# A change to a kernel

A Trainium2 kernel in raw Bass. Each change is traced through the code before it is run; then its result is given, and at the end why.

## The inputs

The reference program's inputs, by name, type and shape:

~~~text
x: float32 [2, 128, 64, 64]
L0_conv_g1: float32 [128]
L0_conv_be1: float32 [128]
L0_conv_g2: float32 [128]
L0_conv_be2: float32 [128]
L0_conv_g3: float32 [128]
L0_conv_be3: float32 [128]
L0_conv_g4: float32 [128]
L0_conv_be4: float32 [128]
L0_conv_qkv_w: float32 [384, 128]
L0_conv_qkv_b: float32 [384]
L0_conv_rpb: float32 [4, 13, 13]
L0_conv_proj_w: float32 [128, 128]
L0_conv_proj_b: float32 [128]
L0_conv_w1: float32 [128, 128]
L0_conv_bl1: float32 [128]
L0_conv_w2: float32 [128, 128]
L0_conv_bl2: float32 [128]
L0_conv_w3: float32 [128, 128]
L0_conv_bl3: float32 [128]
L1_attn_W: float32 [384, 128]
L1_attn_b: float32 [384]
L1_ffn_router_w: float32 [128, 8]
L1_ffn_router_b: float32 [8]
L1_ffn_expert_w: float32 [8, 128, 128]
L1_ffn_expert_b: float32 [8, 128]
~~~

## The kernel

This version passes the check below. Parts that the changes do not touch are left out, as marked.

~~~python
from contextlib import ExitStack
import numpy as np
import concourse.bass as bass
from concourse import mybir
F32 = mybir.dt.float32
BF16 = mybir.dt.bfloat16
ALU = mybir.AluOpType
ACT = mybir.ActivationFunctionType
AX_X = mybir.AxisListType.X
B, C, H, W = 2, 128, 64, 64
TOK = H * W
HEADS, DH, K = 4, 32, 7
GROUPS = 32
NE = 8
# ... lines 15 to 18 left out
NK = KR * KC
# ... lines 20 to 24 left out
CHK = CHR * KC
# ... lines 26 to 30 left out
NQ = QR * QC
BLK = 512
BROWS = BLK // W
NBLK = B * TOK // BLK
T = BLK // P
FAR = -1.0e30
VEC = ["g1", "be1", "g2", "be2", "g3", "be3", "g4", "be4", "bq", "bk", "bv", "bp", "bl1", "bl3", "lbq", "lbk"]
VI = {n: i for i, n in enumerate(VEC)}
# ... lines 39 to 42 left out
def exists(j):
    return not isinstance(j, int) or 0 <= j < NBLK // 2
def wait(eng, sem, value):
    if isinstance(value, int) and value <= 0:
# ... lines 47 to 50 left out
def build(nc, x, kept, prep, rows, rpb, laT, expw, rw, rb, expb, out):
    ctx = ExitStack()
    with ctx:
# ... lines 54 to 56 left out
        def ps(stack, name, shape=(P, 512), dt=F32):
            return stack.enter_context(nc.psum_tensor(name, list(shape), dt))
# ... lines 59 to 79 left out
        EW = sb(ctx, "EW", [P, NE * P])
        RW = sb(ctx, "RW", [P, NE])
        RB = sb(ctx, "RB", [P, NE])
        EBX = sb(ctx, "EBX", [T * NE, T, P])
        rank = sb(ctx, "rank", [P, T, NE])
# ... lines 85 to 99 left out
        with ExitStack() as mem:
# ... lines 101 to 119 left out
            rslot = sb(mem, "rslot", [P, B, BLK])
# ... lines 121 to 125 left out
            yn = sb(mem, "yn", [P, B, BLK])
            TA = [ps(mem, f"TA{i}") for i in range(4)]
            TB = [ps(mem, f"TB{i}") for i in range(B)]
# ... lines 129 to 152 left out
            def over_quads(eng, steps, first, last, end):
                for k in range(first):
                    steps(2 * k)
                with eng.Fori(first, last) as k:
                    steps(2 * k)
                for k in range(last, end):
                    steps(2 * k)
            @block.sync
            def _(sp):
# ... lines 162 to 173 left out
                for cc, c0 in enumerate((0, QC, W - QC)):
# ... lines 175 to 180 left out
                for rc, r0 in enumerate((0, QR, H - QR)):
# ... lines 182 to 191 left out
            def _(pool):
# ... lines 193 to 233 left out
                for e in range(NE):
                    nc.gpsimd.memset(rank[:, :, e:e + 1], float(NE - e)).then_inc(preset, 1)
            @block.scalar
            def _(act):
# ... lines 238 to 240 left out
                nc.scalar.activation(bhi[:, 0], brow[:], ACT.Copy).then_inc(split_done, 1)
                act.wait_ge(rest_done, 1)
                nc.scalar.activation(bhi[:, 1], bres[:, 0], ACT.Copy).then_inc(split_done, 1)
                act.wait_ge(split_done, 2)
                for part in range(2):
                    nc.scalar.activation(bias3[32 * part:32 * part + 1, :, :], bhi[:, part], ACT.Copy).then_inc(split_done, 1)
                act.wait_ge(rest_done, 2)
                nc.scalar.activation(bias3[64:65, :, :], bres[:, 1], ACT.Copy).then_inc(split_done, 1)
                def normalise(i, par, d):
                    j, b = shift(i, par + d)
                    if exists(j):
                        m = B * j + b
                        wait(act, r_turned, m - 1)
                        nc.scalar.activation(rslot[:, b, :], X[:, b, bass.ds(j * BLK, BLK)], ACT.Identity,
# ... lines 255 to 265 left out
                def store_y(i, par):
                    j, b = shift(i, par - 3)
                    if exists(j):
                        m = B * j + b
                        wait(act, y_turned, m + 1)
                        nc.scalar.activation(Y[:, b, bass.ds(j * BROWS + PADT, BROWS), R:R + W],
                                             TB[b][:].rearrange("p (r c) -> p r c", c=W), ACT.Copy).then_inc(y_stored, 1)
# ... lines 273 to 393 left out
            def _(pe):
                mm = nc.tensor.matmul
# ... lines 396 to 398 left out
                mm(wq_be, wqkv_in[:, 0, :], v("be1"), start=True, stop=True)
                mm(wk_be, wqkv_in[:, 1, :], v("be1"), start=True, stop=True)
                mm(wv_be, wqkv_in[:, 2, :], v("be1"), start=True, stop=True)
                mm(w1_be, w123_in[:, 0, :], v("be2"), start=True, stop=True)
                mm(w3_be, w123_in[:, 2, :], v("be4"), start=True, stop=True).then_inc(prep_cols, 1)
                pe.wait_ge(w_scaled, 2)
                mm(w1c_ps, center, w1g[:], start=True, stop=True)
                mm(w3c_ps, center, w3g[:], start=True, stop=True).then_inc(prep_mat, 1)
                pe.wait_ge(cols_done, 5)
                mm(wp_bv, WP, bvc[:], start=True, stop=True).then_inc(prep_bv, 1)
                pe.wait_ge(w1c_done, 2)
                mm(wpz_ps, wp_in, w1c[:], start=True, stop=True).then_inc(prep_mat, 1)
                pe.wait_ge(bpc_done, 1)
                rp = row_ps.rearrange("p (k c) -> p k c", k=3)
                mm(rp[:, 0, :], bvc[:], WP, start=True, stop=True)
                mm(rp[:, 1, :], bpc[:], w1c[:], start=True, stop=True)
                mm(rp[:, 2, :], v("be3"), w123_in[:, 1, :], start=True, stop=True).then_inc(prep_rows, 1)
                pe.wait_ge(gn_mom, 2)
                pe.wait_ge(rows_done, 3)
                mm(gsum, groupavg, mom[:].rearrange("p b s -> p (b s)"), start=True, stop=True).then_inc(gn_avg, 1)
# ... lines 419 to 421 left out
                def turn_r(i, par):
                    j, b = shift(i, par)
                    if exists(j):
# ... lines 425 to 428 left out
                        for t in range(T):
                            ins = nc.tensor.transpose(TA[par][:, t * P:(t + 1) * P], rslot[:, b, t * P:(t + 1) * P], ident)
                        ins.then_inc(r_turned, 1)
                def turn_y(i, par):
                    j, b = shift(i, par - 2)
                    if exists(j):
# ... lines 435 to 438 left out
                        for t in range(T):
                            ins = nc.tensor.transpose(TB[b][:, t * P:(t + 1) * P], yn[:, b, t * P:(t + 1) * P], ident)
                        ins.then_inc(y_turned, 1)
                def keys(i, par):
                    j, b = shift(i, par - 4)
                    if exists(j):
# ... lines 445 to 447 left out
                        mm(KP[b][:], WK[:], Y[:, b, bass.ds(j * BROWS + PADT, BROWS), R:R + W],
# ... lines 449 to 455 left out
        with ExitStack() as mem:
            ystrip = sb(mem, "ystrip", [P, B, YH, KC])
            tcur = sb(mem, "tcur", [P, B, 3, NK])
            V = sb(mem, "V", [CHK, B, NCH, P])
# ... lines 460 to 468 left out
            SP = [ps(mem, f"SP{i}") for i in range(2)]
            PP = [ps(mem, f"PP{i}") for i in range(2)]
            OP = [ps(mem, f"OP{i}") for i in range(2)]
            QV = [ps(mem, f"QV{i}") for i in range(2)]
            VG = 3
            VBANK = (1, 1, 0)
# ... lines 475 to 494 left out
            def _(sp):
                sp.dma_start(LW[:], laT).then_inc(lw_in, 16)
                sp.dma_start(EW[:], expw).then_inc(lw_in, 16)
                sp.dma_start(RW[:], rw).then_inc(lw_in, 16)
                sp.dma_start(RB[:], rb.broadcast_to([P, NE])).then_inc(lw_in, 16)
                sp.wait_ge(ebx_zero, 1)
                for t in range(T):
                    sp.dma_start(EBX[t * NE:(t + 1) * NE, t, :], expb).then_inc(ebx_in, 16)
            @block.gpsimd
            def _(pool):
                nc.gpsimd.memset(FR[:], 0.0).then_inc(frames_zero, 1)
                def table(i, par, d, rc):
                    s, b, m = strip_at(i, par, d)
                    if exists(s):
                        cls = (s > 0) + (s > STRIPS - 2) if isinstance(s, int) else (s + 7) // 8 + (s + 1) // 8
# ... lines 510 to 583 left out
            def _(act):
                def store_v(i, par, d, group):
                    s, b, m = strip_at(i, par, d)
                    if exists(s):
                        wait(act, qv_made, 4 * m + 2 + group)
                        wait(act, pv_done, PAIRS * (m - 1))
                        nc.scalar.activation(V[:, b, VG * group:VG * group + VG, :],
                                             QV[VBANK[group]][0:CHK, 0:VG * P].rearrange("p (c n) -> p c n", c=VG),
                                             ACT.Copy).then_inc(v_ready, 1)
                def exps(i, par, p, d):
                    s, b, m, pp, g = pair_at(i, par, p, d)
                    if exists(s):
# ... lines 596 to 598 left out
                        for t in range(2):
                            nc.scalar.activation(E[:, pp % 2, t, :], S[:, pp % 2, t, :], ACT.Exp,
                                                 bias=smin[:, pp % 2, t:t + 1], scale=-1.0,
                                                 accum_out=esum[:, pp % 2, t:t + 1]).then_inc(exp_done, 1)
                def store_pt(i, par, p, d):
                    s, b, m, pp, g = pair_at(i, par, p, d)
                    if exists(s):
                        wait(act, p_turned, g + 1)
                        wait(act, pv_done, g - 1)
                        nc.scalar.activation(PT[:, pp % 2].rearrange("p c t n -> p (c t n)"), PP[pp % 2][0:CHK, :],
                                             ACT.Copy).then_inc(pt_ready, 1)
                def store_attn(i, par, d):
                    s, b, m = strip_at(i, par, d)
                    if exists(s):
                        wait(act, pv_done, PAIRS * (m + 1))
                        wait(act, strip_ready, m + 3 if not isinstance(m, int) else min(m + 3, NSTRIP))
                        nc.scalar.activation(Y[:, b, PADT:PADT + H, bass.ds(s * QC + R, QC)],
                                             OP[b][:].rearrange("p (r c) -> p r c", c=QC), ACT.Copy).then_inc(attn_stored, 1)
# ... lines 617 to 632 left out
            def _(pe):
                mm = nc.tensor.matmul
                def queries(i, par, d):
                    s, b, m = strip_at(i, par, d)
                    if exists(s):
                        wait(pe, strip_ready, m + 1)
                        wait(pe, v_ready, 3 * m)
                        mm(QV[0][:], WQ[:], ystrip[:, b, PADT:PADT + H, R:R + QC], start=True, stop=True).then_inc(qv_made, 1)
                def values(i, par, d, group):
                    s, b, m = strip_at(i, par, d)
                    if exists(s):
# ... lines 644 to 647 left out
                        for c in range(VG):
                            ch = VG * group + c
                            ins = mm(QV[VBANK[group]][0:CHK, c * P:(c + 1) * P],
                                     ystrip[:, b, CHR * ch:CHR * (ch + 1), :].rearrange("p r c -> p (r c)"), WV[:],
                                     start=True, stop=True)
                        ins.then_inc(qv_made, 1)
                def scores(i, par, p, d):
                    s, b, m, pp, g = pair_at(i, par, p, d)
                    if exists(s):
                        wait(pe, q_ready, HEADS * (m + 1))
                        wait(pe, scored, 2 * (g - 1))
                        for t in range(2):
                            tile = 2 * pp + t
                            ins = mm(SP[pp % 2][:, t * NK:(t + 1) * NK],
                                     Q[:, b, tile].rearrange("p h q -> p (h q)"),
                                     KEY[:, b, QR * tile:QR * tile + KR, bass.ds(s * QC, KC)], start=True, stop=True)
                        ins.then_inc(s_made, 1)
                def turn(i, par, p, d):
                    s, b, m, pp, g = pair_at(i, par, p, d)
                    if exists(s):
                        wait(pe, normed, g + 1)
                        wait(pe, pt_ready, g - 1)
                        for c in range(2):
                            for t in range(2):
                                at = (2 * c + t) * P
                                ins = nc.tensor.transpose(PP[pp % 2][0:CHK, at:at + P],
                                                          FR[:, pp % 2, (2 * t + c) * CHK:(2 * t + c + 1) * CHK], ident)
                        ins.then_inc(p_turned, 1)
                def weigh(i, par, p, d):
                    s, b, m, pp, g = pair_at(i, par, p, d)
                    if exists(s):
# ... lines 679 to 682 left out
                        for h in range(HEADS):
                            hs = slice(h * DH, (h + 1) * DH)
                            for c in range(2):
                                ins = mm(OP[b][hs, 2 * NQ * pp:2 * NQ * (pp + 1)], V[:, b, pp + c, hs],
                                         PT[:, pp % 2, c, :, hs], start=c == 0, stop=c == 1, tile_position=(0, h * DH))
                        ins.then_inc(pv_done, 1)
# ... lines 689 to 706 left out
        with ExitStack() as mem:
            per = {}
            def counter(name, n=1):
                s = sem(name)
                per[name] = (s, n)
                return s
            def done(eng, name, m, n=None):
                s, each = per[name]
                m = min(m, NBLK - 1) if isinstance(m, int) else m
                wait(eng, s, each * m + (each if n is None else n))
            def two(name, shape=(BLK,)):
                return sb(mem, name, [P, B, *shape])
            def one(name):
                return sb(mem, name, [P, 1, BLK])[:].broadcast_to([P, B, BLK])
# ... lines 721 to 726 left out
            den, rden = two("den", (T,)), two("rden", (T,))
            td, osum = one("td"), one("osum")
            tdT, base, acc, oT = (two(n) for n in ("tdT", "base", "acc", "oT"))
            prod = sb(mem, "prod", [P, 2, 4, P])
            half = sb(mem, "half", [P, 2, 2, P])
            psum4 = two("psum4")
            gate = two("gate", (T, NE))
            gateT = sb(mem, "gateT", [T * NE, B, P])
            lg, is1, w1_, first, lg2, is2, w2_, second, ga, gb = (
                two(n, (T, NE)) for n in ("lg", "is1", "wt1", "first", "lg2", "is2", "wt2", "second", "ga", "gb"))
            top1, best1, top2, best2, gap, e2, dn, g1, g2 = (
                two(n, (T,)) for n in ("top1", "best1", "top2", "best2", "gap", "e2", "dn", "gt1", "gt2"))
# ... lines 739 to 746 left out
            M = [ps(mem, f"M{i}") for i in range(2)]
# ... lines 748 to 750 left out
            for name, n in dict(a_copied=1, r_made=1, x_made=1, rt_made=1, rT_ready=1, z1_made=1, xt_made=1, x1_ready=T, x1b_ready=1,
                                xn_ready=T, xn_turned=1, xnT_ready=1, z2_made=1, u_ready=1, u_turned=1, uT_ready=1,
                                z3_made=1, t0_ready=T, p_made=1, tn_ready=T, tn_turned=1, tnT_ready=1, q_made=1,
                                k_made3=1, v_made=1, e_ready=4, v_stored=1, f_ready=2, k_turned=1, kt_ready=1,
                                a_made=1, a_masked=1, num_made=T, state_made=T, state_ready=T, den_ready=2, rden_ready=1,
                                t1_ready=T, td_ready=T, td_turned=1, tdT_ready=1, logits_made=1, gated=1, e2_ready=1,
                                gate_steps=18, g_turned=1, gT_ready=1, eb_made=1, moe_made=2 * T, prods=4 * T, sums=2 * T,
                                chain=4 * T, base_ready=1, osum_ready=1, o_turned=1, oT_ready=1).items():
# ... lines 759 to 766 left out
            inc = lambda ins, name: ins.then_inc(per[name][0], 1)
            tile = lambda t: slice(t * P, (t + 1) * P)
            NPAIR = NBLK // B
            LAG = dict(pre=0, a=1, b=2, e=3, c=4, g=5, d=6, h=7, o=8)
            PEEL = 5
            def over_blocks(eng, steps):
                for i in range(PEEL):
                    steps(i)
                with eng.Fori(PEEL, NPAIR) as i:
                    steps(i)
                for i in range(NPAIR, NPAIR + LAG["o"] // 2):
                    steps(i)
# ... lines 779 to 784 stand in the diff
                def steps(i):
                    for par in range(2):
                        if s := stream(i, par, "o"):
                            j, b, m = s
                            done(sp, "oT_ready", m)
                            sp.dma_start(out[b][:, bass.ds(j * BLK, BLK)], oT[:, b, :]).then_inc(stored[b], 16)
                over_blocks(sp, steps)
                for b in range(B):
                    sp.wait_ge(stored[b], 16 * NPAIR)
            @block.gpsimd
            def _(pool):
                tt = nc.gpsimd.tensor_tensor
                def rstd(k, s, readers):
                    if s:
# ... lines 799 to 801 left out
                        inc(tt(ve[k][:, b, :], mvs[k][:, b, :, 1], eps[:], ALU.add), f"ve{k}")
                        if k in nb:
                            done(pool, f"nb{k}", m - 2)
                            inc(tt(nm[k][:, b, :], mvs[k][:, b, :, 0], minus[:], ALU.mult), f"ve{k}")
                        done(pool, f"ve{k}", m, 1)
                        done(pool, readers, m - 2)
                        inc(tt(rs[k][:, b, :], ve[k][:, b, :], halfneg[:], ALU.pow), f"rs{k}")
                        if k in nb:
                            done(pool, f"rs{k}", m)
                            done(pool, f"ve{k}", m)
                            inc(tt(nb[k][:, b, :], nm[k][:, b, :], rs[k][:, b, :], ALU.mult), f"nb{k}")
                def sums(s, t):
                    if s:
                        j, b, m = s
                        done(pool, "prods", m, 4 * t + 4)
                        inc(tt(half[:, t % 2], prod[:, t % 2, 0:2, :], prod[:, t % 2, 2:4, :], ALU.add), "sums")
                        done(pool, "sums", m, 2 * t + 1)
                        done(pool, "osum_ready", m - 2)
                        inc(tt(psum4[:, b, tile(t)], half[:, t % 2, 0, :], half[:, t % 2, 1, :], ALU.add), "sums")
                def steps(i):
                    for par in range(2):
                        pre, a, b_, e, c, g, d, h, o = (stream(i, par, n) for n in LAG)
                        rstd(3, b_, "xn_ready")
                        rstd(4, e, "t0_ready")
                        rstd(6, g, "td_ready")
# ... lines 827 to 829 left out
                        if b_:
                            j, b, m = b_
                            done(pool, "xt_made", m - 1)
                            inc(tt(xslot[:, b, :], X[:, b, bass.ds(j * BLK, BLK)], b3[:].broadcast_to([P, BLK]), ALU.add),
# ... lines 834 to 837 left out
                        if h:
                            j, b, m = h
                            done(pool, "chain", m)
                            done(pool, "sums", m)
                            done(pool, "o_turned", m - 1)
                            inc(tt(osum[:, b, :], acc[:, b, :], psum4[:, b, :], ALU.add), "osum_ready")
# ... lines 844 to 846 left out
            def _(act):
                copy = lambda dst, src: nc.scalar.activation(dst, src, ACT.Copy)
                def apply(k, s, dst, src, name, reader, tiles=range(T)):
                    if s:
                        j, b, m = s
                        done(act, f"nb{k}", m)
                        done(act, reader, m - 1)
                        for t in tiles:
                            inc(nc.scalar.activation(dst[:, b, tile(t)], src[:, b, tile(t)], ACT.Identity,
                                                     bias=nb[k][:, b, t:t + 1], scale=rs[k][:, b, t:t + 1]), name)
                def evacuate(s, dst, src, made, name, reader, depth=1):
                    if s:
                        j, b, m = s
# ... lines 860 to 866 stand in the diff
                        done(act, "moe_made", m, 2 * t + 1)
                        if t >= 2:
                            done(act, "sums", m, 2 * (t - 2) + 1)
# ... lines 870 to 876 stand in the diff
                        j, b, m = s
                        bias = vec[:, VI[bias]:VI[bias] + 1]
                        done(act, made, m)
# ... lines 880 to 885 stand in the diff
                        for t in tiles:
                            done(act, "state_made", m, t + 1)
                            done(act, "num_made", m, t)
                            inc(copy(state[:, b, (t + 1) % 2, :], SPS[:, b * (P + 1):(b + 1) * (P + 1)]), "state_ready")
                def steps(i):
# ... lines 891 to 901 stand in the diff
                        apply(5, c, tn, t0, "tn_ready", "tn_turned", (0, 1))
                        if e:
                            j, b, m = e
                            done(act, "z2_made", m)
                            done(act, "u_turned", m - 1)
                            done(act, "stats4", m - 1)
                            inc(nc.scalar.activation(u[:, b, :], G[2][:], ACT.Relu), "u_ready")
                        if h:
                            j, b, m = h
                            done(act, "g_turned", m)
                            done(act, "eb_made", m - 2)
                            inc(copy(gateT[:, b, :], M[1][0:T * NE, 0:P]), "gT_ready")
                        if o:
                            j, b, m = o
                            done(act, "o_turned", m)
                            wait(act, stored[b], 16 * j)
# ... lines 918 to 940 stand in the diff
            def _(dve):
                tt, stt, ts = nc.vector.tensor_tensor, nc.vector.scalar_tensor_tensor, nc.vector.tensor_scalar
                def stats(k, s, src, made, between=lambda: None):
                    if s:
                        j, b, m = s
                        done(dve, made, m)
                        done(dve, f"mv{k}", m - 2)
                        for t in range(T):
                            inc(nc.vector.bn_stats(bn[k][:, b, t, :], src(b, t)), f"stats{k}")
                            between()
                        done(dve, f"nb{k}" if k in nb else f"rs{k}", m - 2)
                        done(dve, f"stats{k}", m)
# ... lines 953 to 959 stand in the diff
                        done(dve, "gated", m)
                        done(dve, "base_ready", m)
                        done(dve, "osum_ready", m - 2)
                    for e in range(4):
# ... lines 964 to 973 stand in the diff
                    wide = lambda v: v[:, b, :].unsqueeze(2).broadcast_to([P, T, NE])
                    def pick(n, logits, top, same, weight, best, chosen):
                        if n == 0:
                            return nc.vector.tensor_reduce(top[:, b, :], logits[:, b], AX_X, ALU.max)
                        if n == 1:
                            return tt(same[:, b], logits[:, b], wide(top), ALU.is_equal)
                        if n == 2:
                            return tt(weight[:, b], same[:, b], rank[:], ALU.mult)
                        if n == 3:
                            return nc.vector.tensor_reduce(best[:, b, :], weight[:, b], AX_X, ALU.max)
                        return tt(chosen[:, b], weight[:, b], wide(best), ALU.is_equal)
                    if n == 0:
# ... lines 986 to 992 stand in the diff
                    if 1 <= n <= 5:
                        ins = pick(n - 1, lg, top1, is1, w1_, best1, first)
                    elif n == 6:
                        ins = stt(lg2[:, b], first[:, b], -3.0e38, lg[:, b], ALU.mult, ALU.add)
                    elif 7 <= n <= 11:
                        ins = pick(n - 7, lg2, top2, is2, w2_, best2, second)
                    elif n == 12:
                        ins = tt(gap[:, b, :], top2[:, b, :], top1[:, b, :], ALU.subtract)
                    elif n == 13:
                        done(dve, "e2_ready", m)
                        ins = nc.vector.tensor_scalar_add(dn[:, b, :], e2[:, b, :], 1.0)
                    elif n == 14:
                        ins = nc.vector.reciprocal(g1[:, b, :], dn[:, b, :])
                    elif n == 15:
                        ins = tt(g2[:, b, :], g1[:, b, :], e2[:, b, :], ALU.mult)
                    elif n == 16:
                        ins = tt(ga[:, b], first[:, b], wide(g1), ALU.mult)
                    elif n == 17:
                        ins = tt(gb[:, b], second[:, b], wide(g2), ALU.mult)
                    elif n == 18:
                        done(dve, "prods", m - 2)
                        done(dve, "g_turned", m - 2)
                        done(dve, "chain", m - 2)
                        inc(tt(gate[:, b], ga[:, b], gb[:, b], ALU.add), "gated")
                        return
                    inc(ins, "gate_steps")
                LATE = 13
                def features(s, n, e, r, f):
                    if s:
                        j, b, m = s
                        done(dve, "e_ready", m, 2 * n + 2)
                        done(dve, "a_made", m - 1)
                        done(dve, "num_made", m - 1)
                        inc(stt(f[:, b, :], e[:, b, :], 1.0, r[:, b, :], ALU.min, ALU.add), "f_ready")
# ... lines 1027 to 1033 stand in the diff
                        if b_:
                            j, b, m = b_
                            done(dve, "rT_ready", m)
                            done(dve, "z1_made", m)
                            done(dve, "rs2", m)
                            done(dve, "xn_ready", m - 2)
                            done(dve, "x1b_ready", m - 2)
                        for t in range(T):
                            if b_:
                                inc(stt(x1[:, b, tile(t)], G[1][:, tile(t)], rs[2][:, b, t:t + 1], rT[:, b, tile(t)],
                                        ALU.mult, ALU.add), "x1_ready")
                            late_gate_step()
                        stats(3, b_, lambda b, t: x1[:, b, tile(t)], "x1_ready", late_gate_step)
                        while late:
                            late_gate_step()
                        if a:
                            j, b, m = a
                            done(dve, "rt_made", m - 1)
                            inc(ts(rslot2[:, b, :], X[:, b, bass.ds(j * BLK, BLK)], gn_scale[:, b:b + 1],
                                   res_bias[:, b:b + 1], ALU.mult, ALU.add), "r_made")
                        if pre:
                            j, b, m = pre
                            done(dve, "z1_made", m - 2)
                            inc(nc.vector.tensor_copy(aslot[:, b, :].rearrange("p (r c) -> p r c", c=W),
                                                      Y[:, b, bass.ds(j * BROWS + PADT, BROWS), R:R + W]), "a_copied")
                        if h:
                            j, b, m = h
                            done(dve, "eb_made", m)
                            done(dve, "chain", m - 2)
                            inc(tt(base[:, b, :], t1[:, b, :], M[1][:], ALU.add), "base_ready")
                        stats(4, e, lambda b, t: u[:, b, tile(t)], "u_ready")
                        if g:
                            j, b, m = g
                            done(dve, "num_made", m)
                            done(dve, "rden_ready", m - 2)
                            for n, bank in enumerate((G[3], G[4])):
                                inc(nc.vector.tensor_scalar_add(
                                    den[:, b, 2 * n:2 * n + 2],
                                    bank[:, 0:2 * (P + 1)].rearrange("p (t n) -> p t n", t=2)[:, :, P], 1e-6), "den_ready")
                            done(dve, "den_ready", m)
                            done(dve, "t1_ready", m - 2)
                            inc(nc.vector.reciprocal(rden[:, b, :], den[:, b, :]), "rden_ready")
                            done(dve, "rden_ready", m)
                            done(dve, "base_ready", m - 2)
                            done(dve, "td_ready", m - 2)
                            for t in range(T):
# ... lines 1080 to 1086 stand in the diff
                            done(dve, "xt_made", m)
                            done(dve, "t0_ready", m - 1)
                            inc(tt(x1b[:, b, :], x1[:, b, :], G[1][:], ALU.add), "x1b_ready")
                            done(dve, "z3_made", m)
                            done(dve, "rs4", m)
                            done(dve, "x1b_ready", m)
                            done(dve, "t1_ready", m - 2)
# ... lines 1094 to 1110 stand in the diff
                        if c:
                            j, b, m = c
                            done(dve, "a_made", m)
                            done(dve, "num_made", m - 1)
# ... lines 1115 to 1125 stand in the diff
                over_blocks(dve, steps)
            @block.tensor
            def _(pe):
                mm, turn = nc.tensor.matmul, nc.tensor.transpose
                def bias(bank, name):
                    mm(bank[:].rearrange("p (t n) -> p t n", t=T), ones3[:],
                       bias3[:, BIAS.index(name)].unsqueeze(1).broadcast_to([96, T, P]), start=True, stop=False,
                       skip_group_check=True)
                def linear(bank, src, b, w, last=True):
                    for t in range(T):
                        ins = mm(bank[:, tile(t)], src[:, b, tile(t)], w, start=False, stop=True, skip_group_check=True)
                    return ins
                def turned(s, bank, src, ready, released, name):
                    if s:
                        j, b, m = s
                        done(pe, ready, m)
                        released(m)
# ... lines 1143 to 1157 stand in the diff
                        mine = slice(b * (P + 1), (b + 1) * (P + 1))
                        for t in tiles:
                            out = (G[3], G[4])[t // 2][:, (t % 2) * (P + 1):(t % 2 + 1) * (P + 1)]
                            mm(out, am[:, b, tile(t)], va[:, b, t, :], start=True, stop=False)
                            if t:
                                done(pe, "state_ready", m, t)
                            else:
                                done(pe, "state_ready", m - 1)
                            inc(mm(SPS[:, mine], kt[:, b, tile(t)], va[:, b, t, :], start=False, stop=True,
                                   skip_group_check=True), "state_made")
                            inc(mm(out, qf[:, b, tile(t)], state[:, b, t % 2, :], start=False, stop=True), "num_made")
                def steps(i):
                    for par in range(2):
                        pre, a, b_, e, c, g, d, h, o = (stream(i, par, n) for n in LAG)
                        turned(b_, G[0], rslot2, "r_made", lambda m: done(pe, "kt_ready", m - 3), "rt_made")
                        turned(e, G[2], xn, "xn_ready", lambda m: done(pe, "stats2", m + 1), "xn_turned")
                        if b_:
                            j, b, m = b_
                            done(pe, "a_copied", m)
# ... lines 1177 to 1182 stand in the diff
                            done(pe, "a_masked", m)
                            done(pe, "v_stored", m)
                            done(pe, "gate_steps", m - 2, 1)
                        num(g, (0, 1))
                        if e:
                            j, b, m = e
                            done(pe, "xnT_ready", m)
                            bias(G[2], "z2")
                            inc(linear(G[2], xnT, b, W2[:]), "z2_made")
                        if h:
                            j, b, m = h
                            done(pe, "gated", m)
                            done(pe, "chain", m - 1)
                            inc(turn(M[1][0:T * NE, 0:P], gate[:, b].rearrange("p t e -> p (t e)"), ident), "g_turned")
                        turned(o, G[4], osum, "osum_ready", lambda m: done(pe, "v_stored", m + 3), "o_turned")
                        if h:
                            j, b, m = h
                            done(pe, "gT_ready", m)
                            inc(mm(M[1][:], gateT[:, b, :], EBX[:].rearrange("p t n -> p (t n)"), start=True, stop=True),
                                "eb_made")
# ... lines 1203 to 1209 stand in the diff
                        if e:
                            j, b, m = e
                            done(pe, "uT_ready", m)
# ... lines 1213 to 1235 stand in the diff
                            bias(G[4], "v")
                            inc(linear(G[4], tnT, b, LW[:, 2, :]), "v_made")
                        if a:
                            j, b, m = a
                            done(pe, "a_copied", m)
                            done(pe, "t0_ready", m - 2)
                            done(pe, "stats2", m - 1)
                            bias(G[2], "p")
                            inc(linear(G[2], aslot, b, WP), "p_made")
                        turned(c, G[0], kf, "f_ready", lambda m: None, "k_turned")
                        if c:
                            j, b, m = c
# ... lines 1248 to 1254 stand in the diff
                mm(SPS[:, 0:B * (P + 1)], ones3[:], zero3[:], start=True, stop=True).then_inc(state_zero, 1)
                pe.wait_ge(state_zero, 1)
                over_blocks(pe, steps)
def constants():
    eye = np.eye(P, dtype=np.float32)
    group = np.kron(np.eye(GROUPS), np.full((C // GROUPS, C // GROUPS), GROUPS / C)).astype(np.float32)
    center = (np.eye(P) - np.full((P, P), 1.0 / P)).astype(np.float32)
    causal = np.triu(np.ones((P, P), np.float32))
    return np.concatenate([eye, group, center, causal], axis=1)
def kernel(**inputs):
    import concourse.bacc as bacc
    from concourse.bass_utils import run_bass_kernel_spmd as run
# ... lines 1267 to 1273 left out
    arrays = {
# ... lines 1275 to 1280 left out
        "expw": g[L1 + "ffn_expert_w"].transpose(1, 0, 2).reshape(C, NE * C),
        "rw": g[L1 + "ffn_router_w"],
        "rb": g[L1 + "ffn_router_b"].reshape(1, NE),
# ... lines 1284 to 1293 left out
~~~

## The check

Each version is built for the chip and then run in the instruction-level simulator with its race detector on. The run must end, and the outputs must be finite and agree with the reference within bounds. A version can fail by a data race, a semaphore race, a deadlock, NaN or inf, wrong values, a read of memory that it has not written, or a refusal by the build. The simulator fills memory that was never written with NaN and refuses most reads of bytes that still belong to an earlier tile.

## Change 1, to the kernel above

~~~diff
--- before.py
+++ after.py
@@ -779,6 +779,12 @@
             def stream(i, par, name):
                 j, b = shift(i, par - LAG[name])
                 return (j, b, B * j + b) if exists(j) else None
+            def over(i, par, name="c"):
+                return isinstance(i, int) and 2 * i + par - LAG[name] >= NBLK
+            def router_bank(i, par):
+                return G[0] if over(i, par) else G[3]
+            def expert_banks(i, par, t):
+                return (G[1], G[2]) if over(i, par) and t % 2 else (M[0], M[1])
             block = mem.enter_context(nc.Block())
             @block.sync
             def _(sp):
@@ -860,7 +866,7 @@
                         done(act, made, m)
                         done(act, reader, m - depth)
                         inc(copy(dst[:, b, :], src[:]), name)
-                def experts(s, t):
+                def experts(s, t, bank):
                     if s:
                         j, b, m = s
                         done(act, "gated", m)
@@ -870,7 +876,7 @@
                         else:
                             done(act, "sums", m - 1, 2 * (t + 2) + 1)
                         for e in range(4):
-                            inc(nc.scalar.activation(prod[:, t % 2, e, :], M[0][:, tile(e)], ACT.Copy,
+                            inc(nc.scalar.activation(prod[:, t % 2, e, :], bank[:, tile(e)], ACT.Copy,
                                                      scale=gate[:, b, t, e:e + 1]), "prods")
                 def features(s, n, bank, made, bias, e, r):
                     if s:
@@ -880,6 +886,12 @@
                         done(act, "f_ready", m - 1)
                         inc(nc.scalar.activation(e[:, b, :], bank[:], ACT.Exp, bias=bias), "e_ready")
                         inc(nc.scalar.activation(r[:, b, :], bank[:], ACT.Relu, bias=bias), "e_ready")
+                def gate_exp(s):
+                    if s:
+                        j, b, m = s
+                        done(act, "gate_steps", m, 13)
+                        done(act, "gated", m - 2)
+                        inc(nc.scalar.activation(e2[:, b, :], gap[:, b, :], ACT.Exp), "e2_ready")
                 def running(s, tiles):
                     if s:
                         j, b, m = s
@@ -891,11 +903,10 @@
                     for par in range(2):
                         pre, a, b_, e, c, g, d, h, o = (stream(i, par, n) for n in LAG)
                         evacuate(b_, rT, G[0], "rt_made", "rT_ready", "x1_ready")
-                        if h:
-                            j, b, m = h
-                            done(act, "gate_steps", m, 13)
-                            done(act, "gated", m - 2)
-                            inc(nc.scalar.activation(e2[:, b, :], gap[:, b, :], ACT.Exp), "e2_ready")
+                        if over(i, par):
+                            evacuate(d, tdT, router_bank(i, par), "td_turned", "tdT_ready", "moe_made", depth=2)
+                        if not over(i, par - 1):
+                            gate_exp(h)
                         running(g, (0,))
                         evacuate(e, xnT, G[2], "xn_turned", "xnT_ready", "z2_made")
                         running(g, (1,))
@@ -918,23 +929,26 @@
                             inc(copy(oT[:, b, :], G[4][:]), "oT_ready")
                         apply(5, c, tn, t0, "tn_ready", "tn_turned", (2, 3))
                         running(g, (2, 3))
-                        experts(h, 0)
+                        experts(h, 0, expert_banks(i, par, 0)[0])
                         evacuate(e, uT, G[2], "u_turned", "uT_ready", "z3_made")
                         evacuate(c, tnT, G[0], "tn_turned", "tnT_ready", "v_made")
                         apply(3, b_, xn, x1, "xn_ready", "xn_turned")
-                        experts(h, 1)
+                        experts(h, 1, expert_banks(i, par, 1)[0])
                         features(c, 0, G[0], "q_made", "lbq", eq, rq)
-                        evacuate(d, tdT, G[3], "td_turned", "tdT_ready", "moe_made", depth=2)
+                        if not over(i, par):
+                            evacuate(d, tdT, router_bank(i, par), "td_turned", "tdT_ready", "moe_made", depth=2)
                         features(c, 1, G[1], "k_made3", "lbk", ek, rk)
                         apply(6, g, td, t1, "td_ready", "td_turned")
-                        experts(h, 2)
+                        experts(h, 2, expert_banks(i, par, 2)[0])
+                        if over(i, par):
+                            gate_exp(d)
                         if c:
                             j, b, m = c
                             done(act, "v_made", m)
                             done(act, "num_made", m - 2)
                             inc(copy(va[:, b, :, 0:P], G[4][:].rearrange("p (t n) -> p t n", t=T)), "v_stored")
                         evacuate(c, kt, G[0], "k_turned", "kt_ready", "state_made")
-                        experts(h, 3)
+                        experts(h, 3, expert_banks(i, par, 3)[0])
                 act.wait_ge(preset, 5)
                 over_blocks(act, steps)
             @block.vector
@@ -953,7 +967,7 @@
                         settle(dve, passed["dve"])
                         for t in range(T):
                             inc(nc.vector.bn_aggr(mvs[k][:, b, t, :], bn[k][:, b, t, :]), f"mv{k}")
-                def experts(s, t, between=lambda: None):
+                def experts(s, t, bank, between=lambda: None):
                     if s:
                         j, b, m = s
                         done(dve, "moe_made", m, 2 * t + 2)
@@ -964,10 +978,10 @@
                         if s:
                             if e:
                                 done(dve, "chain", m, 4 * t + e)
-                            inc(stt(acc[:, b, tile(t)], M[1][:, tile(e)], gate[:, b, t, 4 + e:5 + e],
+                            inc(stt(acc[:, b, tile(t)], bank[:, tile(e)], gate[:, b, t, 4 + e:5 + e],
                                     (acc if e else base)[:, b, tile(t)], ALU.mult, ALU.add), "chain")
                         between()
-                def gating(s, n):
+                def gating(s, n, bank=None):
                     if not s:
                         return
                     j, b, m = s
@@ -986,7 +1000,7 @@
                         done(dve, "logits_made", m)
                         done(dve, "gated", m - 2)
                         done(dve, "e2_ready", m - 2)
-                        ins = tt(lg[:, b], G[3][:, 0:T * NE].rearrange("p (t e) -> p t e", t=T),
+                        ins = tt(lg[:, b], bank[:, 0:T * NE].rearrange("p (t e) -> p t e", t=T),
                                  RB[:].unsqueeze(1).broadcast_to([P, T, NE]), ALU.add)
                     else:
                         done(dve, "gate_steps", m, n)
@@ -1027,7 +1041,15 @@
                 def steps(i):
                     for par in range(2):
                         pre, a, b_, e, c, g, d, h, o = (stream(i, par, n) for n in LAG)
-                        late = list(range(LATE, per["gate_steps"][1] + 1))
+                        late = [] if over(i, par - 1) else list(range(LATE, per["gate_steps"][1] + 1))
+                        last = per["gate_steps"][1] + 1 if over(i, par) else LATE
+                        n = 0
+                        def gate_step():
+                            nonlocal n
+                            if n < last:
+                                gating(d, n, router_bank(i, par))
+                                n += 1
+                        early_gate_step = gate_step if over(i, par) else lambda: None
                         def late_gate_step():
                             if late:
                                 gating(h, late.pop(0))
@@ -1080,7 +1102,7 @@
                                 bank, at = (G[3], G[4])[t // 2], (t % 2) * (P + 1)
                                 inc(stt(t1[:, b, tile(t)], bank[:, at:at + P], rden[:, b, t:t + 1], t0[:, b, tile(t)],
                                         ALU.mult, ALU.add), "t1_ready")
-                        experts(h, 0)
+                        experts(h, 0, expert_banks(i, par, 0)[1], early_gate_step)
                         stats(6, g, lambda b, t: t1[:, b, tile(t)], "t1_ready")
                         if e:
                             j, b, m = e
@@ -1094,17 +1116,11 @@
                             for t in range(T):
                                 inc(stt(t0[:, b, tile(t)], G[2][:, tile(t)], rs[4][:, b, t:t + 1], x1b[:, b, tile(t)],
                                         ALU.mult, ALU.add), "t0_ready")
-                        experts(h, 1)
+                        experts(h, 1, expert_banks(i, par, 1)[1], early_gate_step)
                         stats(5, e, lambda b, t: t0[:, b, tile(t)], "t0_ready")
                         features(c, 0, eq, rq, qf)
                         features(c, 1, ek, rk, kf)
-                        n = 0
-                        def gate_step():
-                            nonlocal n
-                            if n < LATE:
-                                gating(d, n)
-                                n += 1
-                        experts(h, 2, gate_step)
+                        experts(h, 2, expert_banks(i, par, 2)[1], gate_step)
                         stats(2, a, lambda b, t: G[2][:, tile(t)], "p_made", gate_step)
                         while n < 8:
                             gate_step()
@@ -1115,11 +1131,11 @@
                             inc(tt(am[:, b, :].rearrange("p (t n) -> p t n", t=T),
                                    G[1][:].rearrange("p (t n) -> p t n", t=T),
                                    causal.unsqueeze(1).broadcast_to([P, T, P]), ALU.mult), "a_masked")
-                        experts(h, 3, gate_step)
+                        experts(h, 3, expert_banks(i, par, 3)[1], gate_step)
                         gate_step()
                         gate_step()
                         gate_step()
-                        while n < LATE:
+                        while n < last:
                             gate_step()
                 dve.wait_ge(lw_in, 64)
                 dve.wait_ge(preset, 5 + NE)
@@ -1143,15 +1159,23 @@
                         for t in range(T):
                             ins = turn(bank[:, tile(t)], src[:, b, tile(t)], ident)
                         inc(ins, name)
-                def experts(s, t):
+                def experts(s, t, banks, spare):
                     if s:
                         j, b, m = s
                         done(pe, "tdT_ready", m)
-                        done(pe, "prods", m, 4 * t)
-                        inc(mm(M[0][:], tdT[:, b, tile(t)], EW[:, 0:BLK], start=True, stop=True), "moe_made")
-                        done(pe, "chain", m, 4 * t)
+                        n = 4 * max(t - 1, 0) if spare else 4 * t
+                        done(pe, "prods", m, n)
+                        inc(mm(banks[0][:], tdT[:, b, tile(t)], EW[:, 0:BLK], start=True, stop=True), "moe_made")
+                        done(pe, "chain", m, n)
                         done(pe, "base_ready", m)
-                        inc(mm(M[1][:], tdT[:, b, tile(t)], EW[:, BLK:], start=True, stop=True), "moe_made")
+                        inc(mm(banks[1][:], tdT[:, b, tile(t)], EW[:, BLK:], start=True, stop=True), "moe_made")
+                def logits(s, bank):
+                    if s:
+                        j, b, m = s
+                        done(pe, "tdT_ready", m)
+                        for t in range(T):
+                            ins = mm(bank[:, t * NE:(t + 1) * NE], tdT[:, b, tile(t)], RW[:], start=True, stop=True)
+                        inc(ins, "logits_made")
                 def num(s, tiles):
                     if s:
                         j, b, m = s
@@ -1177,6 +1201,12 @@
                             done(pe, "a_masked", m - 3)
                             bias(G[1], "z1")
                             inc(linear(G[1], aslot, b, WPZ[:]), "z1_made")
+                        if over(i, par) and d:
+                            for name in ("kt_ready", "a_masked", "v_stored", "t0_ready"):
+                                done(pe, name, NBLK - 1)
+                            done(pe, "gate_steps", d[2] - 1, 1)
+                            turned(d, G[0], td, "td_ready", lambda m: None, "td_turned")
+                            logits(d, G[0])
                         if g:
                             j, b, m = g
                             done(pe, "kt_ready", m)
@@ -1203,7 +1233,7 @@
                         if g:
                             done(pe, "oT_ready", g[2] - 3)
                         num(g, (2, 3))
-                        experts(h, 0)
+                        experts(h, 0, expert_banks(i, par, 0), over(i, par))
                         turned(e, G[2], u, "u_ready", lambda m: None, "u_turned")
                         turned(c, G[0], tn, "tn_ready", lambda m: done(pe, "rT_ready", m + 2), "tn_turned")
                         turned(e, G[1], xslot, "x_made", lambda m: done(pe, "x1_ready", m + 1), "xt_made")
@@ -1213,23 +1243,20 @@
                             for t in range(T):
                                 ins = mm(G[2][:, tile(t)], uT[:, b, tile(t)], W3[:], start=True, stop=True)
                             inc(ins, "z3_made")
-                        experts(h, 1)
+                        experts(h, 1, expert_banks(i, par, 1), over(i, par))
                         if c:
                             j, b, m = c
                             done(pe, "tnT_ready", m)
                             inc(mm(G[0][:], LW[:, 0, :], tnT[:, b, :], start=True, stop=True), "q_made")
-                        turned(d, G[3], td, "td_ready", lambda m: done(pe, "t1_ready", m + 1), "td_turned")
+                        if not over(i, par):
+                            turned(d, G[3], td, "td_ready", lambda m: done(pe, "t1_ready", m + 1), "td_turned")
                         if c:
                             j, b, m = c
                             done(pe, "x1b_ready", m + 1)
                             inc(mm(G[1][:], LW[:, 1, :], tnT[:, b, :], start=True, stop=True), "k_made3")
-                        experts(h, 2)
-                        if d:
-                            j, b, m = d
-                            done(pe, "tdT_ready", m)
-                            for t in range(T):
-                                ins = mm(G[3][:, t * NE:(t + 1) * NE], tdT[:, b, tile(t)], RW[:], start=True, stop=True)
-                            inc(ins, "logits_made")
+                        experts(h, 2, expert_banks(i, par, 2), over(i, par))
+                        if not over(i, par):
+                            logits(d, G[3])
                         if c:
                             j, b, m = c
                             done(pe, "t1_ready", m - 1)
@@ -1248,7 +1275,7 @@
                             for t in range(T):
                                 ins = mm(G[1][:, tile(t)], kf[:, b, tile(t)], qf[:, b, tile(t)], start=True, stop=True)
                             inc(ins, "a_made")
-                        experts(h, 3)
+                        experts(h, 3, expert_banks(i, par, 3), over(i, par))
                 pe.wait_ge(lw_in, 64)
                 pe.wait_ge(ebx_in, 64)
                 pe.wait_ge(preset, 5)
~~~

### Trace

1. The hunks in order.
- Helpers: `over`, `router_bank` (G[0] or G[3]), `expert_banks` ((G[1], G[2]) or (M[0], M[1])).
- ACT `experts` takes `bank` for its read into `prod`.
- ACT `gate_exp(s)` is split out: waits on gate_steps and gated, inc e2_ready.
- ACT `steps`: in the tail the tdT evacuation moves to the front of the step and the exponential moves to after `experts(h, 2)`.
- DVE `experts` and `gating` take a bank; the logits read uses it.
- DVE `steps`: `late`, `last`, `n = 0` and `gate_step` are now set at the top of each `par` pass; `early_gate_step` goes into experts 0 and 1; the former `n = 0` and `gate_step` before experts 2 are removed; the last loop runs to `last`.
- PE `experts`: banks and slacker waits on prods and chain.
- PE `logits` is split out; in the tail the td turn and logits move forward to G[0].

2. Sizes. NBLK = 2 * 4096 / 512 = 16 and NPAIR = 8. With tick = 2i + par, block a = tick-1, b_ = tick-2, e = tick-3, c = tick-4, g = tick-5, d = tick-6, h = tick-7, o = tick-8. `PEEL = 5` gives static i = 0..4, a loop for 5..7, then static 8..11. `over` needs tick - 4 >= 16, so tick 20 to 23; a loop register gives False. Tick 20 has g=15, d=14, h=13, o=12; tick 21 has d=15, h=14; tick 22 has h=15.

3. Does G[0] hold live data when the tail takes it at tick 20? PE waits on kt_ready, a_masked, v_stored and t0_ready for block 15, all from ticks 18 and 19, and on gate_steps of block 13, step 1. The last G[0] reader is the kt evacuation, closed by kt_ready. The logits matmul overwrites the turned td only after `done(pe, "tdT_ready", m)`. At tick 21 the turn waits for gate_steps 14, step 1, the DVE read of the logits. The order of G[0] is sound.

4. Can the odd expert tiles collide in G[1] and G[2]? G[1]'s last earlier reader is a_masked of block 15, G[2]'s is t0 of block 15; both are waited for. With `n = 4 * max(t - 1, 0)`: t=0 and t=1 wait for all of block m-1; t=2 waits for 4 (tile 0, same M banks); t=3 waits for 8 (tile 1, same G banks). ACT reads index 0 and DVE index 1 of the pair PE writes. These agree.

5. Does the ACT reordering lock anything at tick 20? The front evacuation needs td_turned 14, which needs td_ready 14 from ACT at tick 19. `gate_exp(13)` still runs, since tick 19 is not over. `gate_exp(14)` needs thirteen gate steps; the thirteenth falls after experts 3, e=0, whose matmul waits on prods 8 and chain 8, both earlier. No cycle is seen, provided the steps start at zero. Tick 21 skips h=14 in both ACT and DVE (`late = []`), which matches.

6. Does the moved `n = 0` still start the gate steps at zero? `n` is a local of DVE `steps`; `gate_step` takes it by `nonlocal n`. Between the new place and the first use stands unchanged code of the same function, under `if g:`:
`for n, bank in enumerate((G[3], G[4])):`
This is a plain for statement in `steps`, not a comprehension, so it binds that same `n`. After it, n = 1. The earlier text set `n = 0` below this loop, just before `experts(h, 2, gate_step)`, so the clobber did no harm there. The new text has no reset after it: the diff removes those lines, and lines 1080 to 1125 are covered by hunks and printed context, none of which assigns n again except `n += 1`.

7. By hand, ticks 0 to 4: g does not exist, n stays 0, d is None and `gating` returns at once. Tick 5 (i=2, par=1): g = 0, the loop leaves n = 1; d is None, so nothing is emitted.
Tick 6 (i=3, par=0): d = block 0, g = block 1. n = 0 at the top; `over` is False, so `early_gate_step` does nothing; the den loop leaves n = 1. h does not exist (tick-7 = -1), but `between()` still appears in DVE `experts` outside the inner `if s:`, so the first call of `gate_step` in experts 2 runs `gating(d, 1, G[3])`.

8. What does step 1 wait for? Not n == 0, so `else: done(dve, "gate_steps", m, n)`: value 18 * 0 + 1 = 1. The sole increments of gate_steps are `inc(ins, "gate_steps")` in this same `gating`, on DVE. Step 0, which would have brought it to 1, was never emitted. The counter is 0 and DVE is the engine that waits. `wait` returns early for a value <= 0 only, by its printed condition; 1 is emitted. DVE stops for good, and nothing behind it in its queue runs.

9. Could another engine free it? No: PE and ACT only wait on gate_steps (`done(pe, "gate_steps", m - 2, 1)`, `done(act, "gate_steps", m, 13)`). PE soon stops on DVE's signals such as a_masked, ACT on PE, and SP on `stored`. The Trainium skill's hang debugging page names an unsatisfiable set of semaphore waits as a usual cause of a kernel-level hang.

10. Is anything met earlier? Ticks 0 to 5 emit the same work as before: `expert_banks` gives the M banks, `router_bank` gives G[3], and PE `logits` stands where its body stood. The operands in those ticks are unchanged. The skipped read of logits would also leave `lg` unwritten for the max of step 1, but that instruction is behind the wait and is never reached. `gate_step` is bound before its use, so Python tracing ends normally.

11. Weighing. The bank moves in the tail look sound, but the moved initialisation of `n` falls under the den loop that reuses the name. For block 0, gate step 0 is dropped and step 1 waits for it on the same engine, on every schedule. The forecast is a hang at tick 6, ahead of any wrong value or unwritten read.

Verdict before the run: it deadlocks (chance of passing: 3 in 100).

### Result

The version deadlocked.

~~~text
DeadlockException: Deadlock detected!
simulate(): machine quiescent with 18 timeline(s) still parked — deadlock:
  Core 0: DVE waits for an instruction of its own.
  The program has branches, so an instruction said to be still to come may never run.
  Core 0: DVE is stuck at I-6886 (TensorReduce, kernel.py:991): gate_steps (Sem218) is 0 and must be >= 1. DVE I-6886 (TensorReduce, kernel.py:991) would add 1, but DVE is stuck
~~~

## Trying a fix

Steps 6 to 8 found this. The message's TensorReduce I-6886 is gate step 1 in `pick`; gate_steps is 0 because step 0 was skipped. The `den` loop needs its own index: a second `n = 0` could repeat gate steps emitted early in the tail.

~~~diff
--- before.py
+++ after.py
@@ -1089,7 +1089,7 @@
                             done(dve, "num_made", m)
                             done(dve, "rden_ready", m - 2)
-                            for n, bank in enumerate((G[3], G[4])):
+                            for half_at, bank in enumerate((G[3], G[4])):
                                 inc(nc.vector.tensor_scalar_add(
-                                    den[:, b, 2 * n:2 * n + 2],
+                                    den[:, b, 2 * half_at:2 * half_at + 2],
                                     bank[:, 0:2 * (P + 1)].rearrange("p (t n) -> p t n", t=2)[:, :, P], 1e-6), "den_ready")
                             done(dve, "den_ready", m)
~~~

With its own index the `den` loop leaves `n` at 0, so each block gets gate steps 0 to 18 in order. The addresses in `den` stay the same. What remains is the tail, which the hang hid: at tick 20 step 12 precedes `gate_exp(14)`, and G[0], G[1] and G[2] look free by the printed waits. The helper `settle` is left out, so a race there stays a small risk. Chance of passing: 86 in 100.

The patched version passed the check.

The run confirms that a separate index in the `den` loop ends the hang and that the tail passes the same check; the patched version was not run on a chip. The patch cures the fault: gate step 0 is emitted again, no wait is added, and the bank moves and the early gate steps stay. The passing run tested the hunks of the change only together, so none is proven alone. No printed line shows another clash of this kind. The reason given above for not setting `n = 0` again holds for the old place, before `experts(h, 2, ...)`: there the tail has already emitted gate steps in experts 0 and 1. A reset directly after the `den` loop and before `experts(h, 0, ...)` would repeat nothing, so a separate index is the cleaner cure but not the only one (the reset was not run).

## Why change 1 failed

The deciding rule is Python scope: a plain for statement binds its target in the enclosing function, so a closure that takes the name by `nonlocal` sees the value that the loop leaves. The counter then rests on an unsatisfiable self-wait, as the code and the message show.

The den loop also stands in the passing kernel. There `n = 0` was set after it, just before `experts(h, 2, gate_step)`. A chip would hang too, since no engine adds the count (not run).

The trace in hindsight. The forecast was right, and by the real cause. Step 6 decided it, and steps 7 and 8 carry it to the wait.

Step 7 has one false phrase, for ticks 0 to 4: "n stays 0". It is 0 only until the first `gate_step`; each call with `n < last` runs `n += 1` although `gating` returns, and these calls take it to 13. The next pass resets it, so the outcome is unchanged.

Step 9 names the wrong waits for two engines. SP stops on `done(sp, "oT_ready", m)`, which comes before each store, while its waits on `stored` come only after all steps. By the printed order, ACT stops at tick 7 in `gate_exp`, on `gate_steps`, which is DVE's signal and not PE's. For PE the step gives `a_masked` only as an example; by the printed order its first unmet wait is the one on `stats2` for block 5, at tick 7, which is DVE's signal as well. None of these engines can free DVE, so the conclusion of step 9 holds.

Step 8's reading of `wait` rests partly on left-out lines of its body; the message confirms that the wait was emitted. The findings of steps 3 to 5 about the tail banks and ACT order are borne out for the simulator by the patched version, not for a chip.

To carry over. When an initialisation is moved earlier in a function whose closures use it through `nonlocal`, check every plain loop between the new place and the first use for the same name, because a Python for statement rebinds it.
